# A change to a kernel

A Trainium2 kernel in Tile for eight cores. Each change is traced through the code before it is run; then its result is given, and at the end why.

## The inputs

From the reference program:

~~~python
kernel_name = 'mk_seq_postln_d1_jaxref_r4_80aa3b'
~~~

The reference program's inputs, by name, type and shape, before any split over the cores:

~~~text
L0_attn_x: bfloat16 [8, 512, 256]
L0_attn_ln1_w: bfloat16 [256]
L0_attn_ln1_b: bfloat16 [256]
L0_attn_Wqk: bfloat16 [64, 256]
L0_attn_bqk: bfloat16 [64]
L0_attn_Wv: bfloat16 [512, 256]
L0_attn_bv: bfloat16 [512]
L0_attn_Wg: bfloat16 [512, 256]
L0_attn_bg: bfloat16 [512]
L0_attn_Wo: bfloat16 [256, 512]
L0_attn_bo: bfloat16 [256]
L0_attn_ln2_w: bfloat16 [256]
L0_attn_ln2_b: bfloat16 [256]
L0_attn_gamma: bfloat16 [4, 64]
L0_attn_beta: bfloat16 [4, 64]
L0_attn_pos_emb: bfloat16 [65]
L0_ffn_Wfc_s: bfloat16 [256, 1024]
L0_ffn_bfc_s: bfloat16 [1024]
L0_ffn_Wproj_s: bfloat16 [1024, 256]
L0_ffn_bproj_s: bfloat16 [256]
L0_ffn_Wr: bfloat16 [256, 8]
L0_ffn_Wfc: bfloat16 [8, 256, 1024]
L0_ffn_bfc: bfloat16 [8, 1024]
L0_ffn_Wproj: bfloat16 [8, 1024, 256]
L0_ffn_bproj: bfloat16 [8, 256]
~~~

## The kernel

This version passes the check below.

~~~python
import contextlib
import numpy as np
import ml_dtypes
import concourse.bass as bass
from concourse import mybir
from concourse.libnrt import PhysicalAddress, get_dma_mask_from_physical, logical_to_physical_core_id
AF = mybir.ActivationFunctionType
OP = mybir.AluOpType
BF = mybir.dt.bfloat16
F32 = mybir.dt.float32
F16 = mybir.dt.float16
U32 = mybir.dt.uint32
I32 = mybir.dt.int32
E = mybir.EngineType
def _route(arm, rank):
    dst = logical_to_physical_core_id(arm.logical - arm.logical % 8 + rank, arm.node_id_4, trn_type="TRN2")
    return PhysicalAddress.from_phys(dst), get_dma_mask_from_physical(arm.pa.phys, dst)
def _arrivals(arm):
    phys = [logical_to_physical_core_id(arm.logical - arm.logical % 8 + r, arm.node_id_4, trn_type="TRN2") for r in range(8)]
    return sum(bin(get_dma_mask_from_physical(p, phys[0])).count("1") for p in phys[1:])
def input_shard_spec():
    return {"L0_attn_x": (("core_a", "core_b", "hbm"), None, None)}
def _consts():
    P = 128
    r = np.arange(P)
    ident = np.eye(P, dtype=np.float32)
    swap = np.where(r < 64, r, 64 + (r - 64 + 32) % 64)
    perm = np.zeros((P, P), np.float32)
    perm[swap, r] = 1.0
    ff = (r[:, None] % 64 == r[None, :] % 64).astype(np.float32)
    flip = np.zeros((P, P), np.float32)
    flip[r, (r // 64) * 64 + 63 - r % 64] = 1.0
    ones = np.ones((P, P), np.float32)
    ut = (r[:, None] < r[None, :]).astype(np.float32)
    half = 32
    pos = np.arange(512, dtype=np.float32)
    inv = (np.float32(10000.0) ** (-np.arange(half, dtype=np.float32) / np.float32(half))).astype(np.float32)
    sinu = pos[:, None] * inv[None, :]
    sin, cos = np.sin(sinu).T, np.cos(sinu).T
    cs = np.concatenate([cos, cos, -sin, sin], 0)
    one0 = np.zeros((P, P), np.float32)
    one0[0] = 1.0
    cen = np.eye(256, dtype=np.float32) - np.float32(1 / 256)
    cen = np.concatenate([cen[:P], cen[P:]], 1)
    a = np.concatenate([ident, perm, cen], 1).astype(ml_dtypes.bfloat16)
    b = np.concatenate([ff, flip, cs, ones, ut, one0], 1).astype(ml_dtypes.bfloat16)
    iota = np.broadcast_to(np.arange(256)[None], (P, 256))
    aux = np.zeros((P, 4, 4))
    aux[:, :, 0] = r[:, None]
    h = np.concatenate([iota, aux.reshape(P, 16)], 1).astype(np.float16)
    iota8 = np.broadcast_to(np.arange(8)[None], (P, 8))
    slotid = r[:, None] + 128 * (np.arange(8) % 2)[None]
    f = np.concatenate([iota8, slotid], 1).astype(np.float32)
    return a, b, h, f
def kernel(tc, ins, outs):
    nc = tc.nc
    out = outs[0]
    I = {k.replace("L0_attn_", "").replace("L0_ffn_", "f_"): v for k, v in ins.items()}
    cd = [nc.inline_tensor(v, name=f"k_consts{i}") for i, v in enumerate(_consts())]
    rdram = nc.dram_tensor("k_rel", [1, 128], BF)
    V, S, G, T = nc.vector, nc.scalar, nc.gpsimd, nc.tensor
    def row2(ap):
        return ap.rearrange("(r c) -> r c", c=128)
    with (
        tc.sbuf_pool(name="w", bufs=1) as wp,
        tc.sbuf_pool(name="sb", bufs=2) as sb,
        tc.psum_pool(name="ps", bufs=1) as ps,
        contextlib.ExitStack() as es,
    ):
        def W(shape, dt, name):
            return wp.tile(shape, dt, name=name)
        def mm(shape=(128, 512), dt=F32):
            return ps.tile(list(shape), dt, name="mm", tag="mm", bufs=4)
        def tp(shape=(128, 1024), dt=BF):
            return ps.tile(list(shape), dt, name="tp", tag="tp", bufs=2)
        def ac(shape=(128, 2, 256), dt=F32):
            return ps.tile(list(shape), dt, name="ac", tag="ac", bufs=2)
        es.enter_context(tc.manual_schedule())
        vecA = W([32, 128], BF, "vecA")
        V.memset(vecA[:], 0.0)
        lnw = W([32, 128], BF, "lnw")
        V.memset(lnw[:], 0.0)
        S.preload_act_table_set("sqrt_and_others")
        eps = W([128, 1], F32, "eps")
        V.memset(eps[:], 1e-5)
        wu = W([128, 512], BF, "wu")
        V.memset(wu[:], 0.0)
        neghalf = W([128, 4], F32, "neghalf")
        G.memset(neghalf[:], -0.5)
        brow = W([128, 512], BF, "brow")
        G.memset(brow[:], 0.0)
        q, q2, q3 = nc.sync, nc.scalar, nc.gpsimd
        x = W([128, 4, 256], BF, "x")
        ca = W([128, 768], BF, "ca")
        pe = W([1, 65], BF, "pe")
        wqk = W([128, 256], BF, "wqk")
        wv = W([128, 4, 256], BF, "wv")
        wg = W([128, 4, 256], BF, "wg")
        wo = W([128, 2, 512], BF, "wo")
        w2 = W([128, 256], BF, "w2")
        cb = W([128, 1152], BF, "cb")
        xs = I["x"][0].rearrange("(c p) d -> p c d", p=128)
        q.dma_start(out=x[:, 0:2, :], in_=xs[:, 0:2, :])
        q2.dma_start(out=x[:, 2:4, :], in_=xs[:, 2:4, :])
        q.dma_start(out=ca[:], in_=cd[0][:, :])
        q2.dma_start(out=lnw[0:2], in_=row2(I["ln1_w"]))
        q2.dma_start(out=lnw[2:4], in_=row2(I["ln1_b"]))
        q3.dma_start(out=w2[:], in_=I["ln2_w"][None, :].to_broadcast([128, 256]))
        q3.dma_start(out=pe[:], in_=I["pos_emb"][None, :])
        q.dma_start(out=wqk[:], in_=bass.AP(tensor=I["Wqk"], offset=0, ap=[[0, 2], [256, 64], [1, 256]]))
        q2.dma_start(out=vecA[0:1, 0:64], in_=I["bqk"][None, :])
        q.dma_start(out=wo[:], in_=I["Wo"].rearrange("(c p) d -> p c d", p=128))
        q.dma_start(out=vecA[1:5, 0:64], in_=I["gamma"][:, :])
        q.dma_start(out=vecA[5:9, 0:64], in_=I["beta"][:, :])
        ident, perm, cen = ca[:, 0:128], ca[:, 128:256], ca[:, 256:768].rearrange("p (k d) -> p k d", k=2)
        q.dma_start(out=wv[:], in_=I["Wv"].rearrange("(c p) d -> p c d", p=128))
        q.dma_start(out=vecA[17:19], in_=row2(I["bo"]))
        q.dma_start(out=vecA[13:17], in_=row2(I["bg"]))
        q.dma_start(out=wg[:], in_=I["Wg"].rearrange("(c p) d -> p c d", p=128))
        bvb = W([128, 512], BF, "bvb")
        q.dma_start(out=bvb[:], in_=I["bv"][None, :].to_broadcast([128, 512]))
        q.dma_start(out=cb[:], in_=cd[1][:, :])
        ff, flip, cs = cb[:, 0:128], cb[:, 128:256], cb[:, 256:768]
        ones, ut, one0 = cb[:, 768:896], cb[:, 896:1024], cb[:, 1024:1152]
        b2 = W([128, 256], BF, "b2")
        rel = W([1, 128], BF, "rel")
        vecB = W([88, 128], BF, "vecB")
        late = [lambda: q.dma_start(out=b2[:], in_=I["ln2_b"][None, :].to_broadcast([128, 256]))]
        q.dma_start(out=vecB[64:72], in_=row2(I["f_bfc_s"]))
        q.dma_start(out=vecB[0:64], in_=I["f_bfc"].rearrange("e (r c) -> (e r) c", c=128))
        q.dma_start(out=vecB[72:88], in_=I["f_bproj"].rearrange("e (r c) -> (e r) c", c=128))
        bps = W([128, 256], BF, "bps")
        q.dma_start(out=bps[:], in_=I["f_bproj_s"][None, :].to_broadcast([128, 256]))
        wr = W([128, 2, 8], BF, "wr")
        late[0]()
        q.dma_start(out=wr[:], in_=I["f_Wr"].rearrange("(c p) e -> p c e", p=128))
        ch = W([128, 272], F16, "ch")
        cf = W([128, 16], F32, "cf")
        iota, iotat, aux = ch[:, 0:256], ch[:, 0:128], ch[:, 256:272].rearrange("p (c a) -> p c a", c=4)
        iota8, slotid = cf[:, 0:8], cf[:, 8:16]
        every = [W([128, 8, 512], BF, f"every{h}") for h in range(2)]
        vg = W([128, 8, 512], BF, "vg")
        xga = W([128, 2, 4, 384], BF, "xga")
        yTa = W([128, 2, 4, 384], BF, "yTa")
        yte = [W([128, 2, 512], BF, f"yte{i}") for i in range(3)]
        def bn(c, src, st, mv):
            V.bn_stats(st[:, c, :], src)
            V.bn_aggr(mv[:, c, :], st[:, c, :])
        def rstd(mv, cs_):
            n = cs_.stop - cs_.start
            rs = sb.tile([128, n], F32, name="rs", bufs=8)
            G.tensor_scalar(rs[:], mv[:, cs_, 1], 1e-5, None, OP.add)
            G.tensor_tensor(rs[:], rs[:], neghalf[:, 0:n], OP.pow)
            return rs
        def sd(mv, cs_):
            n = cs_.stop - cs_.start
            r = sb.tile([128, n], F32, name="sd", bufs=8)
            S.activation(r[:], mv[:, cs_, 1], AF.Sqrt, bias=eps[:])
            return r
        def recip(r):
            V.reciprocal(r[:], r[:])
            return r
        def transp(dst, blocks, idn, eng):
            t = tp()
            for n, b in enumerate(blocks):
                T.transpose(t[:, 128 * n : 128 * n + 128], b, ident if idn is None else idn)
            eng(dst, t[:, : 128 * len(blocks)])
        def flat(t):
            return t[:].rearrange("p a b -> p (a b)")
        def warm(n):
            p = mm()
            for _ in range(n):
                T.matmul(p[:], wu[:, 0:128], wu[:], start=True, stop=True)
        warm(10)
        st = W([128, 4, 6], F32, "st1")
        mv = W([128, 4, 2], F32, "mv1")
        xn = W([128, 4, 256], BF, "xn")
        sds = []
        for h in range(2):
            for c in (2 * h, 2 * h + 1):
                bn(c, x[:, c, :], st, mv)
            sds.append(sd(mv, slice(2 * h, 2 * h + 2)))
        S.preload_act_table_set("silu_and_others")
        G.tensor_copy(rel[:], pe[:, 32:33].to_broadcast([1, 128]))
        G.tensor_copy(rel[:, 63:96], pe[:, 0:33])
        G.tensor_copy(rel[:, 31:63], pe[:, 32:0:-1])
        hank = W([128, 64], BF, "hank")
        wfc, wpj = [], []
        srcs = [(I["f_Wfc_s"], I["f_Wproj_s"])] + [(I["f_Wfc"][e], I["f_Wproj"][e]) for e in range(8)]
        for e in range(9):
            a = W([128, 2, 1024], BF, f"wfc{e}")
            if e == 0:
                q.dma_start(out=rdram[0:1, 0:128], in_=rel[:, 0:128])
            q.dma_start(out=a[:], in_=srcs[e][0].rearrange("(c p) h -> p c h", p=128))
            if e == 0:
                q.dma_start(out=hank[:], in_=bass.AP(tensor=rdram, offset=0, ap=[[0, 2], [1, 64], [1, 64]]))
                q.dma_start(out=cf[:], in_=cd[3][:, :])
                q.dma_start(out=ch[:], in_=cd[2][:, :])
            b = W([128, 8, 256], BF, f"wpj{e}")
            q.dma_start(out=b[:], in_=srcs[e][1].rearrange("(c p) h -> p c h", p=128))
            wfc.append(a)
            wpj.append(b)
        woT, woW = W([128, 4, 256], BF, "woT"), W([128, 4, 256], BF, "woW")
        def wot(jj):
            p = mm((128, 2, 256))
            for j in (2 * jj, 2 * jj + 1):
                for k in range(2):
                    T.matmul(p[:, j % 2, :], wo[:, k, 128 * j : 128 * j + 128], cen[:, k, :], start=k == 0, stop=k == 1)
            return p
        wqkT = W([128, 2, 128], BF, "wqkT")
        xT = W([128, 2, 512], BF, "xT")
        xtp = [ac((128, 512), BF) for k in range(2)]
        def xnorm(c):
            V.tensor_scalar(xn[:, c, :], x[:, c, :], mv[:, c, 0:1], sds[c // 2][:, c % 2 : c % 2 + 1], OP.subtract, OP.mult)
            for k in range(2):
                T.transpose(xtp[k][:, 128 * c : 128 * c + 128], xn[:, c, 128 * k : 128 * k + 128], ident)
        cL = W([128, 32], F32, "cL")
        t = tp()
        T.transpose(t[:, 0:32], lnw[:], ident[0:32, 0:32])
        tq = tp()
        for k in range(2):
            T.transpose(tq[:, 128 * k : 128 * k + 128], wqk[:, 128 * k : 128 * k + 128], perm)
        recip(sds[0])
        xnorm(0)
        xnorm(1)
        recip(sds[1])
        warm(2)
        xnorm(2)
        xnorm(3)
        V.tensor_copy(cL[:], t[:, 0:32])
        V.tensor_copy(flat(wqkT), tq[:, 0:256])
        V.tensor_scalar(xT[:, 0, :], xtp[0][:], cL[:, 0:1], cL[:, 2:3], OP.mult, OP.add)
        V.tensor_copy(vecA[0:9, 64:96], vecA[0:9, 32:64])
        V.tensor_copy(vecA[0:9, 96:128], vecA[0:9, 0:32])
        S.activation(xT[:, 1, :], xtp[1][:], AF.Identity, scale=cL[:, 1:2], bias=cL[:, 3:4])
        wop = [wot(0)]
        u_ps = ac((128, 512))
        for k in range(2):
            T.matmul(u_ps[:], wqkT[:, k, :], xT[:, k, :], start=k == 0, stop=k == 1)
        cA = W([128, 32], F32, "cA")
        t = tp()
        T.transpose(t[:, 0:32], vecA[:], ident[0:32, 0:32])
        V.tensor_copy(cA[:], t[:, 0:32])
        wvT = W([128, 2, 512], BF, "wvT")
        transp(flat(wvT), [wv[:, j, 128 * k : 128 * k + 128] for k in range(2) for j in range(4)], None, V.tensor_copy)
        u = W([128, 512], BF, "u")
        S.activation(u[:], u_ps[:], AF.Silu, bias=cA[:, 0:1])
        wgT = W([128, 2, 512], BF, "wgT")
        transp(flat(wgT), [wg[:, j, 128 * k : 128 * k + 128] for k in range(2) for j in range(4)], None, S.copy)
        bob = W([128, 2], BF, "bob")
        G.tensor_copy(bob[:], cA[:, 17:19])
        TT = {}
        def head(h, eng=V):
            tt = W([128, 512], BF, f"T{h}")
            eng.tensor_scalar(tt[:], u[:], cA[:, 1 + h : 2 + h], cA[:, 5 + h : 6 + h], OP.mult, OP.add)
            eng.tensor_tensor(tt[:], tt[:], cs, OP.mult)
            TT[h] = tt
        v = vg[:, 0:4, :]
        gT = vg[:, 4:8, :]
        def val(c):
            p = mm()
            for k in range(2):
                T.matmul(p[:], xT[:, k, 128 * c : 128 * c + 128], wvT[:, k, :], start=k == 0, stop=k == 1)
            return p
        def val2(c, p):
            vb = sb.tile([128, 512], F32, name="vb")
            V.tensor_tensor(vb[:], p[:], bvb[:], OP.add)
            S.activation(v[:, c, :], vb[:], AF.Silu)
        def gate(j):
            p = mm()
            for k in range(2):
                T.matmul(p[:], wgT[:, k, 128 * j : 128 * j + 128], xT[:, k, :], start=k == 0, stop=k == 1)
            S.activation(gT[:, j, :], p[:], AF.Silu, bias=cA[:, 13 + j : 14 + j])
        head(2)
        head(1, G)
        bias = W([128, 128], F32, "bias")
        G.memset(bias[:], -1e30)
        vp = [val(0), val(1)]
        kf = W([128, 512], BF, "kf")
        kfp = ac((128, 512))
        T.matmul(kfp[:], ff, TT[2][:], start=True, stop=True)
        S.copy(kf[:], kfp[:])
        val2(0, vp[0])
        head(3)
        S.copy(woT[:, 0:2, :], wop[0][:])
        wop.append(wot(1))
        bop = tp((128, 256), F32)
        for k in range(2):
            T.matmul(bop[0:1, :], bob[:, k : k + 1], cen[:, k, :], start=k == 0, stop=k == 1)
        S.copy(brow[0:1, 0:256], bop[0:1, :])
        G.tensor_tensor(brow[0:1, 256:512], brow[0:1, 0:256], w2[0:1, :], OP.mult)
        vp.append(val(2))
        lk = W([128, 4, 128], BF, "lk")
        aos = {}
        def ln_bias(c, pool):
            aos[c] = pool((128, 256), F32)
            T.matmul(aos[c][:], one0, brow[:, 0:256], start=True, stop=False)
        p = mm()
        for c in range(4):
            s_ = slice(128 * c, 128 * c + 128)
            T.matmul(p[:, s_], TT[3][:, s_], ff, start=True, stop=True)
        val2(1, vp[1])
        S.copy(flat(lk), p[:])
        vp.append(val(3))
        ln_bias(0, ac)
        ln_bias(1, ac)
        head(0)
        S.copy(woT[:, 2:4, :], wop[1][:])
        w2b = w2[:, None, :].to_broadcast([128, 2, 256])
        G.tensor_tensor(woW[:, 0:2, :], woT[:, 0:2, :], w2b, OP.mult)
        G.tensor_tensor(woW[:, 2:4, :], woT[:, 2:4, :], w2b, OP.mult)
        val2(2, vp[2])
        val2(3, vp[3])
        gate(0)
        bp = tp((128, 64), F32)
        T.matmul(bp[:], flip, hank[:], start=True, stop=True)
        V.tensor_copy(bias[0:64, 0:64], bp[0:64])
        V.tensor_copy(bias[64:128, 64:128], bp[64:128])
        p = mm()
        for c in range(4):
            s_ = slice(128 * c, 128 * c + 128)
            T.matmul(p[:, s_], kf[:, s_], TT[0][:, s_], start=True, stop=True)
        z = W([128, 4, 128], F32, "z")
        V.scalar_tensor_tensor(z[:], p[:].rearrange("p (a b) -> p a b", a=4), 1.0 / 64, bias[:, None, :].to_broadcast([128, 4, 128]), OP.mult, OP.add)
        at = W([128, 4, 128], BF, "at")
        V.scalar_tensor_tensor(at[:], z[:], 0.0, z[:], OP.max, OP.mult)
        gate(1)
        kvp = mm()
        for c in range(4):
            T.matmul(kvp[:], lk[:, c, :], v[:, c, :], start=c == 0, stop=c == 3)
        kv = W([128, 512], BF, "kv")
        S.mul(kv[:], kvp[:], 1.0 / 512)
        gate(2)
        gate(3)
        t = tp()
        T.transpose(t[:, 0:88], vecB[:], ident[0:88, 0:88])
        cB = W([128, 88], F32, "cB")
        S.copy(cB[:], t[:, 0:88])
        S.preload_act_table_set("sqrt_and_others")
        gd = W([128, 4, 512], BF, "gd")
        def attend(h):
            s_ = slice(256 * h, 256 * h + 256)
            for jj in range(2):
                p = mm((128, 2, 256))
                for i in range(2):
                    j = 2 * jj + i
                    T.matmul(p[:, i, :], kv[:, 128 * j : 128 * j + 128], TT[1][:, s_], start=True, stop=False)
                    for c in range(2):
                        T.matmul(p[:, i, 128 * c : 128 * c + 128], v[:, 2 * h + c, 128 * j : 128 * j + 128], at[:, 2 * h + c, :], start=False, stop=c == 1)
                V.tensor_tensor(gd[:, 2 * jj : 2 * jj + 2, s_], p[:], gT[:, 2 * jj : 2 * jj + 2, s_], OP.mult)
        xb = W([128, 4, 256], F32, "xb")
        G.tensor_tensor(xb[:], x[:], b2[:, None, :].to_broadcast([128, 4, 256]), OP.add)
        G.memset(xga[:, :, :, 256:384], 0.0)
        for t in yte:
            G.memset(t[:], 0.0)
        x2 = wv
        x2T = wvT
        y1 = W([128, 4, 256], F32, "y1")
        sq = W([128, 256], F32, "sq")
        mv2 = W([128, 4, 2], F32, "mv2")
        st3, mv3 = W([128, 4, 6], F32, "st3"), W([128, 4, 2], F32, "mv3")
        rsq, rs3, aoc = [None] * 4, [None] * 2, [None] * 4
        def outproj(c):
            for j in range(4):
                T.matmul(aos[c][:], gd[:, j, 128 * c : 128 * c + 128], woT[:, j, :], start=False, stop=j == 3)
            S.activation(sq[:], aos[c][:], AF.Square, scale=1.0 / 16, accum_out=mv2[:, c, 1:2])
            rsq[c] = sd(mv2, slice(c, c + 1))
        def weighted(c, pool):
            ao = aoc[c] = pool((128, 256), F32)
            T.matmul(ao[:], one0, brow[:, 256:512], start=True, stop=False)
            for j in range(4):
                T.matmul(ao[:], gd[:, j, 128 * c : 128 * c + 128], woW[:, j, :], start=False, stop=j == 3)
        def resid1(c, ready=False):
            if not ready:
                recip(rsq[c])
            V.scalar_tensor_tensor(y1[:, c, :], aoc[c][:], rsq[c][:], xb[:, c, :], OP.mult, OP.add)
        def aggr(h):
            for c in (2 * h, 2 * h + 1):
                V.bn_aggr(mv3[:, c, :], st3[:, c, :])
            rs3[h] = sd(mv3, slice(2 * h, 2 * h + 2))
        def norm(c):
            V.tensor_scalar(x2[:, c, :], y1[:, c, :], mv3[:, c, 0:1], rs3[c // 2][:, c % 2 : c % 2 + 1], OP.subtract, OP.mult)
        def x2t(h):
            t = tp((128, 2, 256))
            for i in range(2):
                for k in range(2):
                    T.transpose(t[:, k, 128 * i : 128 * i + 128], x2[:, 2 * h + i, 128 * k : 128 * k + 128], ident)
            return t
        def x2t_copy(h, t, eng=V.tensor_copy):
            eng(x2T[:, :, 256 * h : 256 * h + 256], t[:])
        def norm_act(h):
            recip(rs3[h])
            nb = sb.tile([128, 2], F32, name="nb")
            V.scalar_tensor_tensor(nb[:], mv3[:, 2 * h : 2 * h + 2, 0], -1.0, rs3[h][:], OP.mult, OP.mult)
            for c in (2 * h, 2 * h + 1):
                S.activation(x2[:, c, :], y1[:, c, :], AF.Identity, scale=rs3[h][:, c % 2 : c % 2 + 1], bias=nb[:, c % 2 : c % 2 + 1])
        hs = every[0]
        def logits(h):
            for c in (2 * h, 2 * h + 1):
                for k in range(2):
                    T.matmul(lg[h][:, c % 2, :], x2T[:, k, 128 * c : 128 * c + 128], wr[:, k, :], start=k == 0, stop=k == 1)
        def shared_fc(j, h):
            s_ = slice(0, 512) if h == 2 else slice(256 * h, 256 * h + 256)
            p = mm((128, s_.stop - s_.start))
            for k in range(2):
                T.matmul(p[:], wfc[0][:, k, 128 * j : 128 * j + 128], x2T[:, k, s_], start=k == 0, stop=k == 1)
            S.activation(hs[:, j, s_], p[:], AF.Gelu_apprx_tanh, bias=cB[:, 64 + j : 65 + j])
        attend(0)
        attend(1)
        for c in (0, 1):
            outproj(c)
            weighted(c, tp)
            resid1(c)
            V.bn_stats(st3[:, c, :], y1[:, c, :])
        for c in (2, 3):
            ln_bias(c, mm)
            outproj(c)
        aggr(0)
        for c in (2, 3):
            weighted(c, mm)
        warm(4)
        resid1(2)
        recip(rsq[3])
        norm_act(0)
        resid1(3, True)
        V.bn_stats(st3[:, 2, :], y1[:, 2, :])
        V.bn_stats(st3[:, 3, :], y1[:, 3, :])
        aggr(1)
        S.preload_act_table_set("gelu_apprx_tanh_and_others")
        lg = [ac((128, 2, 8)) for h in range(2)]
        x2t_copy(0, x2t(0))
        warm(2)
        recip(rs3[1])
        norm(2)
        norm(3)
        logits(0)
        shared_fc(0, 0)
        shared_fc(1, 0)
        x2b = x
        G.tensor_tensor(x2b[:], x2[:], bps[:, None, :].to_broadcast([128, 4, 256]), OP.add)
        mx = W([128, 4, 8], F32, "mx")
        mi = W([128, 4, 8], U32, "mi")
        def top(h):
            for c in (2 * h, 2 * h + 1):
                V.max(mx[:, c, :], lg[h][:, c % 2, :])
            for c in (2 * h, 2 * h + 1):
                V.max_index(mi[:, c, :], mx[:, c, :], lg[h][:, c % 2, :])
        xt1 = x2t(1)
        shared_fc(2, 0)
        shared_fc(3, 0)
        top(0)
        x2t_copy(1, xt1)
        logits(1)
        top(1)
        for j in range(4, 6):
            shared_fc(j, 2)
        ef = W([128, 4, 2], F32, "ef")
        V.tensor_copy(ef[:], mi[:, :, 0:2])
        i8 = iota8[:, None, None, :].to_broadcast([128, 4, 2, 8])
        eb = ef[:, :, :, None].to_broadcast([128, 4, 2, 8])
        mk = W([128, 2, 4, 2, 8], BF, "mk")
        V.tensor_tensor(mk[:, 0], i8, eb, OP.is_equal)
        V.tensor_tensor(mk[:, 1], i8, eb, OP.is_gt)
        sel = W([128, 2, 4, 8], BF, "sel")
        mkf = mk[:].rearrange("p t c i e -> p (t c) i e")
        V.tensor_tensor(sel[:].rearrange("p t c e -> p (t c) e"), mkf[:, :, 0, :], mkf[:, :, 1, :], OP.add)
        d = W([128, 4], F32, "d")
        V.tensor_tensor(d[:], mx[:, :, 0], mx[:, :, 1], OP.subtract)
        th = W([128, 4], F32, "th")
        S.activation(th[:], d[:], AF.Tanh, scale=0.5)
        rk = tp((128, 12, 8), F32)
        for c in range(4):
            T.matmul(rk[:, 2 * c : 2 * c + 2, :], ones, sel[:, 1, c, None, :].to_broadcast([128, 2, 8]), start=c == 0, stop=False, skip_group_check=True)
            T.matmul(rk[:, 8 + c : 12, :], ones, sel[:, 0, c, None, :].to_broadcast([128, 4 - c, 8]), start=False, stop=False, skip_group_check=True)
        for c in range(4):
            T.matmul(rk[:, 2 * c + 1, :], ut, sel[:, 0, c, :], start=False, stop=c == 3, skip_group_check=True)
        rk4 = rk[:, 0:8, :].rearrange("p (c a) e -> p c a e", a=2)
        tmp = W([128, 4, 2, 8], F32, "tmp")
        V.tensor_tensor(tmp[:], mk[:, 0], rk4[:, :, 1, None, :].to_broadcast([128, 4, 2, 8]), OP.mult)
        sl = W([128, 4, 2], F32, "sl")
        V.tensor_reduce(sl[:], tmp[:], axis=mybir.AxisListType.X, op=OP.add)
        G.tensor_copy(aux[:, :, 1], sl[:, :, 0])
        G.tensor_copy(aux[:, :, 2], th[:])
        G.tensor_scalar(aux[:, :, 3], th[:], -0.5, 0.5, OP.mult, OP.add)
        Pm = every[1][:].rearrange("p (c a) f -> p c (a f)", a=2).bitcast(F16)
        pa = [sb.tile([128, 256], F16, name="pa", bufs=4) for c in range(4)]
        for j in range(6, 8):
            shared_fc(j, 2)
        for j in range(4):
            shared_fc(j, 1)
        cnt = W([1, 74], I32, "cnt")
        cv = cnt[:, 0:64].rearrange("p (e a) -> p e a", e=8)
        def regs(a, b, engines, lo, hi, why):
            _, vv = nc.values_load_multi_w_load_instructions(cnt[0:1, a:b], engines=engines, min_val=lo, max_val=hi, skip_runtime_bounds_check_because=why)
            return list(vv)
        pairs = "counts of at most 512 tokens, clamped to at least 1 on the device"
        place = "sums of the counts of at most 256 pairs"
        before = "counts of at most 384 tokens"
        half = "counts of at most 256 tokens, clamped to at least 1 on the device"
        rest = "the last expert has at most 128 of a chunk's 256 pairs, so its slots start at 128 or later"
        eng_of = {E.PE: T, E.Activation: S, E.DVE: V}
        def shapes(engine):
            eng = eng_of[engine]
            for b in range(0, 8, 4):
                vals = [[(1, n)] for n in regs(64 + b, 68 + b, (engine,), 1, 512, pairs)]
                if b:
                    vals[3].append((256, 2))
                eng.move_shape([eng.shape_register(b + e) for e in range(4)], vals)
            eng.move_shape([eng.shape_register(8 + h) for h in range(2)], [[(1, n)] for n in regs(72, 74, (engine,), 1, 256, half)])
        def onehot(c, i):
            V.tensor_scalar((Pm[:, c, 0:256] if i else pa[c][:]), iota, sl[:, c, i : i + 1], None, OP.is_equal)
        onehot(0, 0)
        onehot(0, 1)
        V.tensor_copy(cv[:, :, 0:4], rk4[0:1, :, 0, :].rearrange("p c e -> p e c"))
        V.tensor_copy(cv[:, :, 4:8], rk[0:1, 8:12, :].rearrange("p c e -> p e c"))
        V.tensor_scalar(cnt[:, 64:72], rk[0:1, 11, :], 1.0, None, OP.max)
        V.tensor_scalar(cv[:, 7, 0:4], rk4[0:1, :, 0, 7], -128.0, None, OP.add)
        V.tensor_tensor(cnt[:, 73:74], cv[:, 7, 7:8], cv[:, 7, 5:6], OP.subtract)
        V.tensor_copy(cnt[:, 72:73], cv[:, 7, 5:6])
        V.scalar_tensor_tensor(cv[:, 7, 6:7], cv[:, 7, 6:7], 256.0, cv[:, 7, 5:6], OP.add, OP.subtract)
        V.tensor_scalar(cnt[:, 72:74], cnt[:, 72:74], 1.0, None, OP.max)
        V.tensor_tensor(cnt[:, 71:72], cnt[:, 72:73], cnt[:, 73:74], OP.max)
        shapes(E.Activation)
        for c in range(4):
            if c < 3:
                onehot(c + 1, 0)
            V.tensor_tensor(Pm[:, c, 0:256], Pm[:, c, 0:256], pa[c][:], OP.add)
            if c < 3:
                onehot(c + 1, 1)
        acc = [ac() for h in range(2)]
        for h in range(2):
            T.matmul(acc[h][:], ident, x2b[:, h::2, :], start=True, stop=False, skip_group_check=True)
        def shared_proj(c):
            for j in range(8):
                yield T.matmul(acc[c % 2][:, c // 2, :], hs[:, j, 128 * c : 128 * c + 128], wpj[0][:, j, :], start=False, stop=False, skip_group_check=True)
        filler = (m for c in range(4) for m in shared_proj(c))
        for _ in range(8):
            next(filler)
        gp = [[mm((128, 2, 256)) for k in range(2)] for h in range(2)]
        for h in range(2):
            for c in (2 * h, 2 * h + 1):
                for k in range(2):
                    T.matmul(gp[h][k][:, c % 2, :], x2[:, c, 128 * k : 128 * k + 128], Pm[:, c, 0:256], start=c % 2 == 0, stop=True, skip_group_check=True)
        for _ in range(8):
            next(filler)
        shapes(E.PE)
        dve = (E.DVE,)
        off, pre = [None] * 8, [None] * 8
        def places(e):
            off[e] = regs(8 * e, 8 * e + 4, dve, 0, 128, rest) if e == 7 else regs(8 * e, 8 * e + 4, dve, 0, 256, place)
            pre[e] = [0] + regs(8 * e + 4, 8 * e + 7, dve, 0, 384, before)
        places(0)
        for k in range(2):
            S.copy(xga[:, k, 0:2, 0:256], gp[0][k][:])
        for k in range(2):
            (S.copy if k else V.tensor_copy)(xga[:, k, 2:4, 0:256], gp[1][k][:])
        tc.no_sync_barrier()
        ax_ps = tp((128, 8, 4), F32)
        for b in range(8):
            T.matmul(ax_ps[:, b, :], Pm[:, b // 2, 128 * (b % 2) : 128 * (b % 2) + 128], aux[:, b // 2, :], start=True, stop=True)
        ax = W([128, 8, 4], F32, "ax")
        xge, hTs, pp = [None] * 8, [None] * 8, [None] * 8
        def part(buf, e, c):
            return (buf[:, :, c, 128:384] if e == 7 else buf[:, :, c, :])[:, :, bass.ds(off[e][c], 128)]
        def within(t, e, c):
            o = 256 * (c // 2) if c % 2 == 0 and (e == 7 or c == 0) else bass.ds(pre[e][c], 128)
            return t[:, :, o : o + 128] if isinstance(o, int) else t[:, :, o]
        def fetch(e, cs_=range(4)):
            if xge[e] is None:
                xge[e] = sb.tile([128, 2, 512], BF, name="xge", bufs=3)
            for c in cs_:
                V.tensor_copy(within(xge[e], e, c), part(xga, e, c))
        def fc(e, j):
            pr, ar = T.shape_register(e), S.shape_register(e)
            if j == 0:
                hTs[e] = sb.tile([128, 8, 512], BF, name="hT")
            p = mm((128, 2, 256) if e == 7 else (128, 512))
            def split(t):
                return t.rearrange("p (h n) -> p h n", h=2) if e == 7 else t
            for k in range(2):
                T.matmul(p[:].shape_from_register(pr), wfc[1 + e][:, k, 128 * j : 128 * j + 128], split(xge[e][:, k, 0:512]).shape_from_register(pr), start=k == 0, stop=k == 1)
            S.activation(split(hTs[e][:, j, :]).shape_from_register(ar), p[:].shape_from_register(ar), AF.Gelu_apprx_tanh, bias=cB[:, 8 * e + j : 8 * e + j + 1])
        def proj_last(h):
            pr = T.shape_register(8 + h)
            t = [mm((128, 256)) for k in range(2)]
            for k in range(2):
                for j in range(8):
                    T.matmul(t[k][:].shape_from_register(pr), wpj[8][:, j, 128 * k : 128 * k + 128], hTs[7][:, j, 256 * h : 256 * h + 256].shape_from_register(pr), start=j == 0, stop=j == 7)
            return t
        def proj(e, j):
            pr = T.shape_register(e)
            if pp[e] is None:
                pp[e] = [tp((128, 512), F32) for k in range(2)]
            for k in range(2):
                T.matmul(pp[e][k][:].shape_from_register(pr), wpj[1 + e][:, j, 128 * k : 128 * k + 128], hTs[e][:, j, :].shape_from_register(pr), start=j == 0, stop=j == 7)
        def collect(e):
            dr, ar = V.shape_register(e), S.shape_register(e)
            dst = yte[e % 3]
            for k in range(2):
                b = cB[:, 72 + 2 * e + k : 73 + 2 * e + k]
                if e == 6 and k:
                    S.activation(dst[:, k, 0:512].shape_from_register(ar), pp[e][k][:].shape_from_register(ar), AF.Identity, bias=b)
                else:
                    V.tensor_scalar(dst[:, k, 0:512].shape_from_register(dr), pp[e][k][:].shape_from_register(dr), b, None, OP.add)
            for c in range(4 if e < 6 else 0):
                scatter(e, (c,))
                if e + 3 < 8:
                    fetch(e + 3, (c,))
        def scatter(e, cs_):
            for c in cs_:
                V.tensor_copy(part(yTa, e, c), within(yte[e % 3], e, c))
        def evac_last(t, h, k, eng):
            r = eng.shape_register(8 + h)
            d, p, b = yte[1][:, k, 256 * h : 256 * h + 256].shape_from_register(r), t[k][:].shape_from_register(r), cB[:, 86 + k : 87 + k]
            if eng is S:
                S.activation(d, p, AF.Identity, bias=b)
            else:
                V.tensor_scalar(d, p, b, None, OP.add)
        fetch(0)
        V.tensor_copy(ax[:], ax_ps[:])
        gt = W([128, 8], F32, "gt")
        V.tensor_tensor(gt[:], ax[:, :, 1], slotid, OP.is_equal)
        V.tensor_tensor(gt[:], gt[:], ax[:, :, 2], OP.mult)
        V.tensor_tensor(gt[:], gt[:], ax[:, :, 3], OP.add)
        Gm = vg
        for e in (1, 2):
            places(e)
            fetch(e)
        shapes(E.DVE)
        places(3)
        for j in range(8):
            fc(0, j)
            for _ in range(2):
                next(filler, None)
        def expert(e):
            for j in range(12):
                if e < 7 and j < 8:
                    fc(e + 1, j)
                if j > 3:
                    proj(e, j - 4)
                if e == 0:
                    next(filler, None)
            G.tensor_scalar(Gm[:, e, 0:128], iotat, ax[:, e, 0:1], gt[:, e : e + 1], OP.is_equal, OP.mult)
            collect(e)
            if e + 4 < 8:
                places(e + 4)
        y = gd[:].rearrange("p a (b d) -> p (a b) d", d=256)
        def back(blocks, pool, eng):
            n = len(blocks)
            t = pool((128, 256 * n), BF)
            for i, b in enumerate(blocks):
                for k in range(2):
                    T.transpose(t[:, 256 * i + 128 * k : 256 * i + 128 * k + 128], yTa[:, k, b // 2, 128 * (b % 2) : 128 * (b % 2) + 128], ident)
            d = y[:, blocks[0], :] if n == 1 else y[:, blocks[0] : blocks[1] + 1 : blocks[1] - blocks[0], :]
            eng(d, t[:] if n == 1 else t[:].rearrange("p (b d) -> p b d", b=n))
        def combine_mm(c):
            h, i = c // 2, c % 2
            for b in range(2 * c, 2 * c + 2):
                T.matmul(acc[i][:, h, :], Gm[:, b, 0:128], y[:, b, :], start=False, stop=b % 2 == 1, skip_group_check=True)
        def last():
            t0, t1 = proj_last(0), proj_last(1)
            G.tensor_scalar(Gm[:, 7, 0:128], iotat, ax[:, 7, 0:1], gt[:, 7:8], OP.is_equal, OP.mult)
            evac_last(t0, 0, 0, V)
            S.preload_act_table_set("sqrt_and_others")
            scatter(6, (0, 1))
            evac_last(t0, 0, 1, V)
            scatter(6, (2,))
            scatter(7, (0, 1))
            scatter(6, (3,))
            back((0, 2), tp, S.copy)
            back((1,), mm, V.tensor_copy)
            back((3,), mm, V.tensor_copy)
            evac_last(t1, 1, 0, V)
            return t1
        expert(0)
        cc = es.enter_context(tc.collective(replica_groups=[list(range(8))], shared_outs=[t[:] for t in every], sems=4))
        for e in range(1, 7):
            expert(e)
        t1 = last()
        mine = [W([128, 256], BF, f"mine{c}") for c in range(4)]
        st4, mv4 = W([128, 4, 6], F32, "st4"), W([128, 4, 2], F32, "mv4")
        rs4 = [None] * 4
        def stat(c, part=None):
            if part != 1:
                V.bn_stats(st4[:, c, :], acc[c % 2][:, c // 2, :])
            if part != 0:
                V.bn_aggr(mv4[:, c, :], st4[:, c, :])
                rs4[c] = sd(mv4, slice(c, c + 1))
        def send(c):
            recip(rs4[c])
            V.tensor_scalar(mine[c][:], acc[c % 2][:, c // 2, :], mv4[:, c, 0:1], rs4[c][:], OP.subtract, OP.mult)
            rows = out[:, 128 * c : 128 * c + 128, :].rearrange("r p d -> p r d")
            dst = every[c // 2][:, :, 256 * (c % 2) : 256 * (c % 2) + 256]
            for arm in tc.SwitchCoreId([E.Pool, E.SP]):
                rank = arm.logical % 8
                if rank:
                    pa, mask = _route(arm, 0)
                    cc.remote_dma(dst[:, rank, :], mine[c][:], remote_sem=cc.sems[c], pid=pa.pnc, routing_id=pa.rid, dma_engine_mask=mask)
                else:
                    if c == 0:
                        cc.wait_entry_barrier(synchronizes=[t[:] for t in every])
                    nc.sync.dma_start(out=rows[:, 0], in_=mine[c][:])
                    cc.wait_inc(cc.sems[c], _arrivals(arm), acquire=[dst])
                    nc.sync.dma_start(out=rows[:, 1:8], in_=dst[:, 1:8, :])
        for c in range(2):
            combine_mm(c)
        stat(0, 0)
        evac_last(t1, 1, 1, V)
        stat(0, 1)
        scatter(7, (2, 3))
        back((4, 6), tp, S.copy)
        stat(1, 0)
        back((5, 7), mm, S.copy)
        send(0)
        stat(1, 1)
        combine_mm(2)
        send(1)
        combine_mm(3)
        stat(2)
        stat(3)
        send(2)
        send(3)
~~~

## The check

Each version is built for the chip and then run in the instruction-level simulator with its race detector on. The run must end, and the outputs must be finite and agree with the reference within bounds. A version can fail by a data race, a semaphore race, a deadlock, NaN or inf, wrong values, a read of memory that it has not written, or a refusal by the build. The simulator fills memory that was never written with NaN and refuses most reads of bytes that still belong to an earlier tile. Tile gives a tile its slot at its first write; tiles of one tag take their slots in the order in which the code first writes them, while other ready work may be reordered; a deadlock over slots is found when the kernel is built.

## Change 1, to the kernel above

~~~diff
--- before.py
+++ after.py
@@ -630,16 +630,15 @@
         places(3)
         for j in range(8):
             fc(0, j)
-            for _ in range(2):
-                next(filler, None)
+            next(filler, None)
         def expert(e):
             for j in range(12):
                 if e < 7 and j < 8:
                     fc(e + 1, j)
                 if j > 3:
                     proj(e, j - 4)
-                if e == 0:
-                    next(filler, None)
+                if 0 < e < 5 and j in (1, 3):
+                    next(filler)
             G.tensor_scalar(Gm[:, e, 0:128], iotat, ax[:, e, 0:1], gt[:, e : e + 1], OP.is_equal, OP.mult)
             collect(e)
             if e + 4 < 8:
@@ -662,21 +661,23 @@
             G.tensor_scalar(Gm[:, 7, 0:128], iotat, ax[:, 7, 0:1], gt[:, 7:8], OP.is_equal, OP.mult)
             evac_last(t0, 0, 0, V)
             S.preload_act_table_set("sqrt_and_others")
-            scatter(6, (0, 1))
+            scatter(6, (0,))
             evac_last(t0, 0, 1, V)
-            scatter(6, (2,))
+            scatter(6, (1,))
             scatter(7, (0, 1))
-            scatter(6, (3,))
-            back((0, 2), tp, S.copy)
+            scatter(6, (2, 3))
+            back((0,), tp, S.copy)
+            back((2,), tp, S.copy)
             back((1,), mm, V.tensor_copy)
             back((3,), mm, V.tensor_copy)
             evac_last(t1, 1, 0, V)
-            return t1
-        expert(0)
+            evac_last(t1, 1, 1, V)
+        for e in range(5):
+            expert(e)
         cc = es.enter_context(tc.collective(replica_groups=[list(range(8))], shared_outs=[t[:] for t in every], sems=4))
-        for e in range(1, 7):
-            expert(e)
-        t1 = last()
+        expert(5)
+        expert(6)
+        last()
         mine = [W([128, 256], BF, f"mine{c}") for c in range(4)]
         st4, mv4 = W([128, 4, 6], F32, "st4"), W([128, 4, 2], F32, "mv4")
         rs4 = [None] * 4
@@ -687,7 +688,6 @@
                 V.bn_aggr(mv4[:, c, :], st4[:, c, :])
                 rs4[c] = sd(mv4, slice(c, c + 1))
         def send(c):
-            recip(rs4[c])
             V.tensor_scalar(mine[c][:], acc[c % 2][:, c // 2, :], mv4[:, c, 0:1], rs4[c][:], OP.subtract, OP.mult)
             rows = out[:, 128 * c : 128 * c + 128, :].rearrange("r p d -> p r d")
             dst = every[c // 2][:, :, 256 * (c % 2) : 256 * (c % 2) + 256]
@@ -704,19 +704,25 @@
                     nc.sync.dma_start(out=rows[:, 1:8], in_=dst[:, 1:8, :])
         for c in range(2):
             combine_mm(c)
+        back((4, 6), tp, S.copy)
         stat(0, 0)
-        evac_last(t1, 1, 1, V)
+        scatter(7, (2,))
         stat(0, 1)
-        scatter(7, (2, 3))
-        back((4, 6), tp, S.copy)
         stat(1, 0)
+        scatter(7, (3,))
+        recip(rs4[0])
+        stat(1, 1)
         back((5, 7), mm, S.copy)
         send(0)
-        stat(1, 1)
+        recip(rs4[1])
         combine_mm(2)
         send(1)
         combine_mm(3)
-        stat(2)
-        stat(3)
+        stat(2, 0)
+        stat(2, 1)
+        stat(3, 0)
+        recip(rs4[2])
+        stat(3, 1)
         send(2)
+        recip(rs4[3])
         send(3)
~~~

### Trace

1. The hunks in order:
 - `fc(0, j)` loop: one `next(filler, None)` per trip instead of two. This touches PE writes to `acc` and reads of `hs` and `wpj[0]`.
 - `expert`: the filler of expert 0 goes. Experts 1 to 4 call a bare `next(filler)` at j 1 and 3.
 - `last()`: scatters of expert 6 are regrouped, `back((0, 2))` becomes two `tp` tiles, and `evac_last(t1, 1, 1, V)` moves in (`yte[1]`, a `mm` slot).
 - `tc.collective` now opens after expert 4 instead of after expert 0 (`every`, `cc.sems`).
 - `send` loses `recip`.
 - Tail: `back((4, 6))` moves ahead of `scatter(7, (2,))` and `(3,)`, the `stat` halves are reordered, and four `recip` calls are placed by hand.

2. Can the bare `next(filler)` raise StopIteration, or can terms be lost? The generator yields 4 × 8 = 32 matmuls. Before the first expert 8 + 8 = 16 are taken. The fc loop takes 8, making 24, where the old loop reached 32. Experts 1, 2, 3 and 4 take two each, making 26, 28, 30 and 32. The 32nd call still meets a yield, and no call follows because `0 < e < 5` is false for 5 and 6. All 32 terms land, the last eight being c = 3 into `acc[1][:, 1, :]`.

3. Do those late terms harm an accumulation group? Each writes with `start=False`, after the identity matmul that opened `acc[h]` with `start=True` over `x2b[:, h::2, :]`. `ac` has two slots, both held by `acc`, and no later `ac()` call appears. `combine_mm(3)` comes long after expert 4 in PE program order, so the order of adding changes but the sum does not.

4. Can a remote core write `every[0]` while a filler still reads it as `hs`? The last filler read is in expert 4 at j = 3. `expert(4)` is traced completely before `tc.collective(... shared_outs=...)`. `Pm`, in `every[1]`, was last read for `ax_ps`, earlier still. Had the collective stayed after expert 0, eight reads of `hs` would lie after it; the move puts them all before it. `wait_entry_barrier` and `_arrivals` are untouched, and `cc` is bound before the first `send`.

5. Scatter order in `yTa` matters, since each scatter copies 128 columns and spills past its count, to be overwritten by the next expert. Per chunk the new order is:
 - chunk 0: 6, then 7
 - chunk 1: 6, then 7
 - chunk 2: 6 in `last()`, 7 in the tail
 - chunk 3: 6 in `last()`, 7 in the tail

 Expert 7 follows expert 6 everywhere. Source buffers are `yte[6 % 3] = yte[0]` and `yte[7 % 3] = yte[1]`, and nothing rewrites `yte[0]` in between.

6. `back((4, 6), tp, S.copy)` now reads `yTa` before expert 7 reaches chunks 2 and 3. Does it transpose stale columns? Blocks 4 and 6 give `b // 2` = 2 and 3 with `b % 2` = 0, so columns 0:128. For e = 7, `part` uses `buf[:, :, c, 128:384]` at `off` 0 to 128, so expert 7 writes only columns 128 to 383. The string `rest` states the bound, and `cv[:, 7, 0:4]` has 128 subtracted to match. Columns 0:128 are therefore final once `scatter(6, (2, 3))` has run, which `last()` now issues. Blocks 5 and 7 cover columns 128:256, and `back((5, 7))` follows both tail scatters.

7. Blocks 0 to 3: `back((0,))`, `back((2,))`, `back((1,))` and `back((3,))` all stand after `scatter(7, (0, 1))`. With one block, `t` is [128, 256] BF and `d` is `y[:, 0, :]` or `y[:, 2, :]`, also [128, 256]. The n == 1 branch handles that shape, and ScalarE reading bf16 from PSUM into SBUF is legal in the PSUM page of the Trainium skill.

8. Slots of `tp`, two in all: `pp[6]` held both and `collect(6)` reads both before `last()`. `back((0,))` and `back((2,))` take them. `back((4, 6))` takes one after the `S.copy` of block 0, which is earlier in the trace. None of these first writes needs a reader that is issued later.

9. Slots of `mm`, four: `proj_last(0)` and `proj_last(1)` hold all four. `back((1,))` and `back((3,))` need the two of `t0`, whose evacuations (0, 0) and (0, 1) stand earlier on VectorE. `back((5, 7))` needs one further free slot, and the block 1 and 3 copies and both `t1` evacuations all precede it. The moved evacuation shortens a lifetime, so no slot cycle forms.

10. Does the moved `evac_last(t1, 1, 1, V)` disturb `yte[1]`? It writes [:, 1, 256:512]. `scatter(7, (0, 1))` reads from 0 and from `pre[7][1]`, which is at most 128, so up to column 255. `scatter(7, (2,))` reads from 256, and chunk 3 from 256 plus a count. Both `k` halves are written before either tail scatter is issued on VectorE, and Tile orders accesses to one tile.

11. Each `rs4` must receive exactly one reciprocal between its `sd` and its `send`. For 0: `stat(0, 1)`, `recip`, `send(0)`. For 1: `stat(1, 1)`, `recip` after `send(0)`, then `send(1)`. For 2: `stat(2, 1)`, `recip` after `stat(3, 0)`, `send(2)`. For 3: `stat(3, 1)`, `recip` after `send(2)`, `send(3)`. None is missing or doubled, and each `stat(c, 0)` precedes its `stat(c, 1)`. Tag `sd` has 8 slots and 12 users; the four new ones reuse those of `sds` and `rsq[0:2]`, long read.

12. PSUM bank sharing: `acc[0]` holds c = 0 and 2. `send(0)` reads it on VectorE before `combine_mm(2)` writes it; the skill's PSUM page makes such an overlap a collision, but both name one tile and Tile serializes a same-bank pair of two engines. `send(1)` likewise precedes `combine_mm(3)` on `acc[1]`, and `stat(1, 0)` and `stat(1, 1)` precede both. `combine_mm(2)` needs y blocks 4 and 5, both copied earlier.

13. Weighing: the riskiest new access is `back((4, 6))` ahead of expert 7's scatters, closed by the `128:384` slice in `part`. Next is the late read of `hs`, closed by opening the collective after expert 4. The filler count ends at exactly 32. No fault was found, so a pass is forecast; the remaining doubt lies in the unseen builder of `tc.collective`.

Verdict before the run: it passes the check (chance of passing: 90 in 100).

### Result

The version passed the check.

## Why change 1 passed

A near version failed with a data race:

~~~text
concourse.bass_interp.WorkerRaceCondition: Worker process crashed during simulation: 1 (exit code 1)
Worker 1 raised bass_rust.RaceCondition: Multi-core race on every0_159: prior op issued by core 0, current op issued by core 2 (detected on core 0)
WRITE(every0_159) without proper synchronization with prior op READ(every0_159) which is core 0 PE instruction #667, but this WRITE is only synchronized with core 0 PE instructions through #526.
Prior Instruction I-4846 :  PE Ldweights in=[dt.bfloat16@every0_159_set+1408:[[4096, 128], [1, 128]]] tile_size=(128, 128) tile_position=(0, 0)  layer=timed_kernel
[cut]
~~~

From that version to this one:

~~~diff
--- before.py
+++ after.py
@@ -673,8 +673,9 @@
             evac_last(t1, 1, 0, V)
             evac_last(t1, 1, 1, V)
-        expert(0)
+        for e in range(5):
+            expert(e)
         cc = es.enter_context(tc.collective(replica_groups=[list(range(8))], shared_outs=[t[:] for t in every], sems=4))
-        for e in range(1, 7):
-            expert(e)
+        expert(5)
+        expert(6)
         last()
         mine = [W([128, 256], BF, f"mine{c}") for c in range(4)]
~~~

The shared projection reads `every[0]` under the name `hs`, and the other cores later write the same bytes through `dst`. In the code, `tc.collective(... shared_outs=...)` announces those buffers, and the two runs fit an ordering that covers only accesses traced before the collective opens. The read in the message is traced ahead of the `wait_entry_barrier` call in `send(0)` and was still not ordered, so the place of that call is not what decides.

The first hunk of change 1 moves eight of the 32 filler matmuls into experts 1 to 4, two each. Its second hunk makes that safe: `for e in range(5): expert(e)` comes before the collective, so the 32nd read, in expert 4 at j = 3, is also before it.

The near version opened the collective after `expert(0)`. Its message names a PE read at offset 1408 = 2 × 512 + 384, which is `hs[:, 2, 384:512]`: the 27th filler matmul (c = 3, j = 2), issued in expert 2. Core 2 writes row 2 of `every[0]`; `send(1)` covers columns 256:512 there, so it hits those bytes. The message says the write was ordered only through PE #526, while the read is #667. The two versions differ only in the lines that move the experts across the collective.

In the kernel before the change the fc loop exhausted the filler, at 16 + 16 = 32, before `expert(0)`. All reads thus preceded the collective.

On a chip. No chip run of this version is shown, and a pass in the simulator leaves that open.

The trace in hindsight. The forecast was right, decided by step 4 on the count from step 2. Recounted: 16 + 8 + 2 + 2 + 2 + 2 = 32, and the eight late reads are the 25th to 32nd. One remark in step 3 is false, without effect on the verdict: the order of adding into `acc` does not change, since the identity matmuls, the 32 filler matmuls and the `combine_mm` calls follow one another in the same order in both versions. Step 4 treats the opening of the collective as what orders earlier reads against remote writes, which rests on builder lines not printed; the near run supports it, since its message reports a read traced after the collective as unordered. The pass settles the doubt that step 13 left about `tc.collective`, in the simulator only. The slot orders of steps 8 and 9 built without a deadlock.

To carry over. When reads of a buffer that is reused as a collective's shared output are moved later, count them to the last one and check that it is traced before the collective opens.
